# A change to a kernel

A Trainium2 kernel in Tile for eight cores. Each change is traced through the code before it is run; then its result is given, and at the end why.

## The inputs

From the reference program:

~~~python
kernel_name = 'mk_adaln_d1_jaxref_r4_b65933'
~~~

The reference program's inputs, by name, type and shape, before any split over the cores:

~~~text
L0_attn_x: bfloat16 [1, 2048, 512]
L0_attn_Wq: bfloat16 [512, 512]
L0_attn_Wk: bfloat16 [128, 512]
L0_attn_Wv: bfloat16 [128, 512]
L0_attn_Wo: bfloat16 [512, 512]
L0_ffn_router_w: bfloat16 [512, 64]
L0_ffn_router_bias: bfloat16 [64]
L0_ffn_wg: bfloat16 [64, 512, 128]
L0_ffn_wu: bfloat16 [64, 512, 128]
L0_ffn_wd: bfloat16 [64, 128, 512]
L0_ffn_swg: bfloat16 [2, 512, 512]
L0_ffn_swu: bfloat16 [2, 512, 512]
L0_ffn_swd: bfloat16 [2, 512, 512]
L0_c: bfloat16 [1, 512]
L0_wmod: bfloat16 [512, 3072]
~~~

## The kernel

This version passes the check below. Parts that the changes do not touch are left out, as marked.

~~~python
import contextlib
import numpy as np
import ml_dtypes
import concourse.bass as bass
import concourse.tile as tile
from concourse import mybir
BF = mybir.dt.bfloat16
F32 = mybir.dt.float32
F16 = mybir.dt.float16
I32 = mybir.dt.int32
ACT = mybir.ActivationFunctionType
OP = mybir.AluOpType
# ... lines 13 to 15 left out
W = 16
X = 6
WX = 8
BIG = 1024.0
GROUPS = [list(range(8))]
# ... lines 21 to 23 left out
def _tables():
    bf = ml_dtypes.bfloat16
    p = np.arange(128)
    ident = np.eye(128, dtype=np.float32)
# ... lines 28 to 44 left out
        for qt in range(2):
# ... lines 46 to 65 left out
    half = np.broadcast_to(np.concatenate([iw, ix])[None], (128, 1024 + 48 * WX)).astype(np.float16)
# ... lines 67 to 73 left out
def kernel(tc, ins, outs):
# ... lines 75 to 77 left out
    d_shared = nc.inline_tensor(t_shared, name="tab_shared")
# ... lines 79 to 86 left out
    NT = (128 - W) // WX
    with (
        tc.sbuf_pool(name="cst", bufs=1) as cst,
        tc.sbuf_pool(name="wrk", bufs=1) as wrk,
        tc.sbuf_pool(name="rot", bufs=2) as rot,
        tc.psum_pool(name="ps", bufs=1) as ps,
        contextlib.ExitStack() as scopes,
    ):
        att_scope = tc.sbuf_pool(name="att", bufs=1)
        att = att_scope.__enter__()
        def psA(name, dt=F32):
            n = 1024 if dt == F32 else 2048
            return ps.tile([128, n], dt, tag="A", bufs=2, name=name)
        def psB(name, dt=F32):
            n = 512 if dt == F32 else 1024
            return ps.tile([128, n], dt, tag="B", bufs=4, name=name)
        nc.scalar.preload_act_table_set("natural_log_exp_and_others")
        wkr = att.tile([128, 2, 512], BF, name="wkr")
        wqr = att.tile([128, 4, 512], BF, tag="wqr", name="wqr")
        wm = [att.tile([128, 4, 512], BF, name="wm%d" % j) for j in range(6)]
        wmd = ins["L0_wmod"][:, :].rearrange("(p k) n -> p k n", k=4)
        def load_wm(j):
            nc.sync.dma_start(out=wm[j][:], in_=wmd[:, :, j * 512 : (j + 1) * 512])
        xt = att.tile([128, 5, 512], BF, name="xt")
# ... lines 111 to 122 stand in the diff
        load_wm(1)
        nc.sync.dma_start(out=wkr[:, 1, :], in_=ins["L0_attn_Wv"][:, :])
        ident = csh[:, 0:128]
        upper = csh[:, 128:256]
        mlow = csh[:, 256:384]
        mdiag = csh[:, 384:512]
        delta = csh[:, 512:1024]
        ones32 = csh[:, 1024:1056]
        cco = cst.tile([128, 1288], BF, name="cco")
        nc.sync.dma_start(out=cco[:], in_=d_core[bass.ds(pid, 1), :, :].rearrange("o p n -> (o p) n"))
        nc.sync.dma_start(out=csh[:, 128:], in_=d_shared[:, 128:])
# ... lines 134 to 138 left out
        wor = att.tile([128, 4, 512], BF, name="wor")
# ... lines 140 to 146 left out
        rbias = cst.tile([128, 64], BF, name="rbias")
        nc.sync.dma_start(out=rbias[:], in_=ins["L0_ffn_router_bias"][None, :].to_broadcast([128, 64]))
        chf = cst.tile([128, 1024 + 48 * WX], F16, name="chf")
        nc.sync.dma_start(out=chf[:], in_=d_half[:, :])
        iota_w = chf[:, 0:1024]
        iota_x = chf[:, 1024:]
        ce = cst.tile([64, 64 + 48 + NT + 1], F32, name="ce")
        nc.sync.dma_start(out=ce[:], in_=d_e64[:, :])
        blk = ce[:, 0:64]
# ... lines 156 to 164 stand in the diff
        wu = wrk.tile([128, 8, 4, 128], BF, name="wu")
        nc.sync.dma_start(out=wu[:], in_=ins["L0_ffn_wu"][:, :, :].rearrange("e (p k) f -> p e k f", k=4))
        swd = wrk.tile([128, 8, 512], BF, name="swd")
        nc.sync.dma_start(out=swd[:], in_=ins["L0_ffn_swd"][:, :, :].rearrange("s (j p) d -> p (s j) d", p=128))
        scopes.enter_context(
            tc.manual_schedule(
                engines={
                    mybir.EngineType.PE,
                    mybir.EngineType.Activation,
                    mybir.EngineType.DVE,
                    mybir.EngineType.Pool,
# ... lines 176 to 181 stand in the diff
        nc.vector.tensor_copy(cf[:], cT[:])
        ex = wrk.tile([128, 4], F32, name="ex")
        nc.scalar.activation(ex[:], cf[:], ACT.Exp, scale=-1.0)
        nc.vector.tensor_scalar(out=ex[:], in0=ex[:], scalar1=1.0, scalar2=None, op0=OP.add)
# ... lines 186 to 188 left out
        nc.vector.tensor_tensor(out=sc[:], in0=cf[:], in1=rc[:], op=OP.mult)
# ... lines 190 to 192 left out
        def mod_mm(pm, n, j, strided):
            for ch in range(4):
                cols = slice(ch, 512, 4) if strided else slice(ch * 128, ch * 128 + 128)
                for k in range(4):
                    nc.tensor.matmul(
                        pm[:, 8 * n + 2 * ch : 8 * n + 2 * ch + 2],
# ... lines 199 to 203 left out
        def mod_sum(pm, n, name):
            r = wrk.tile([128, 4 * n], F32, name=name)
            nc.vector.tensor_reduce(
                out=r[:], in_=pm[:, 0 : 8 * n].rearrange("p (c t) -> p c t", t=2), axis=AX.X, op=OP.add
# ... lines 208 to 211 left out
        xn = att.tile([128, 5, 512], BF, name="xn")
        def ln1_stats(t):
            st = rot.tile([128, 6], F32, name="st1", bufs=4)
            nc.vector.bn_stats(st[:], xt[:, t, :])
            nc.vector.bn_aggr(mv1[:, t, :], st[:])
        def ln1_rstd(a, b):
            lnv = rot.tile([128, 5], F32, name="lnv")
            nc.scalar.activation(lnv[:, a:b], mv1[:, a:b, 1], ACT.Ln, bias=eps[:])
            nc.scalar.activation(rs1[:, a:b], lnv[:, a:b], ACT.Exp, scale=-0.5)
        def ln1_norm(t, eng):
            eng.tensor_scalar(
# ... lines 223 to 228 stand in the diff
        ln1_stats(0)
        ln1_norm(2, nc.gpsimd)
# ... lines 231 to 253 stand in the diff
            pt = psB("pt_h", BF)
            for t in (2, 3, 0, 1, 4):
                nc.tensor.transpose(pt[:, t * 128 : (t + 1) * 128], xn[:, t, c:512:4], ident)
            ph.append(pt)
        wkT = att.tile([128, 4, 2, 128], BF, name="wkT")
        def wk_transpose(hh):
            pt = psA("pt_wk", BF)
            for c in range(4):
                nc.tensor.transpose(pt[:, c * 128 : (c + 1) * 128], wkr[:, hh, c:512:4], ident)
            nc.scalar.activation(wkT[:, :, hh, :], pt[:, 0:512].rearrange("p (c n) -> p c n", c=4), ACT.Copy)
        wk_transpose(0)
        pm1 = psA("pm1")
# ... lines 266 to 270 left out
        for c in range(4):
            if c % 2 == 0:
                nc.vector.tensor_scalar(
                    out=hT[:, c, :], in0=ph[c][:, 0:640], scalar1=ca[:, c : c + 1], scalar2=m1[:, c : c + 1], op0=OP.mult, op1=OP.add
                )
            else:
                nc.scalar.activation(hT[:, c, :], ph[c][:, 0:640], ACT.Identity, scale=ca[:, c : c + 1], bias=m1[:, c : c + 1])
        kT = att.tile([128, 640], BF, name="kT")
        pk = psA("pk")
# ... lines 280 to 283 left out
        qT = att.tile([128, 4, 256], BF, name="qT")
# ... lines 285 to 303 left out
        R = [att.tile([128, 512], BF, name="R%d" % q) for q in range(2)]
        pT = [att.tile([128, 3, 4, 512], BF, name="pT%d" % q) for q in range(2)]
        pTs = [att.tile([128, 512], BF, name="pTs%d" % q) for q in range(2)]
        x1 = wrk.tile([128, 2, 512], F32, name="x1")
        for qt in range(2):
            nc.gpsimd.memset(mx[qt][:], 0.0)
        def max_unit(qt, u):
            g, k2 = u // 2, u % 2
            pA = psA("pS")
            nmask = 388 if qt == 0 else 260
            base = qt * 128
            def s_mm(c0, c1, k0, start, stop):
                for kk in range(2):
                    r = slice(32 * (2 * k2 + kk), 32 * (2 * k2 + kk) + 32)
                    nc.tensor.matmul(
                        pA[:, kk * 512 + c0 : kk * 512 + c1],
                        lhsT=qT[r, g, base : base + 128],
                        rhs=kT[r, k0 : k0 + c1 - c0],
                        start=start,
                        stop=stop,
                    )
            if qt == 1:
                s_mm(260, 388, base + 128, True, True)
            for kk in range(2):
                nc.tensor.matmul(pA[:, kk * 512 : kk * 512 + nmask], lhsT=ident, rhs=mq[:, qt, 0:nmask], start=True, stop=False)
            s_mm(132, 260 if qt == 1 else 388, base, False, False)
            s_mm(0, 128, base + 256, False, False)
            s_mm(128, 132, 512, False, True)
            c = 64 * k2 + g
            nc.vector.tensor_reduce(
                out=mx[qt][:, c : c + 33 : 32],
                in_=pA[:].rearrange("p (a b) -> p a b", a=2)[:, :, 0:388],
                axis=AX.X,
                op=OP.max,
                negate=True,
            )
        def max_end(qt):
            pt = psB("pt_m", BF)
            nc.tensor.transpose(pt[:, 0:128], mx[qt][:], ident)
            nc.vector.scalar_tensor_tensor(
                out=R[qt][:].rearrange("p (g q) -> p g q", g=4),
                in0=pt[:, None, 0:128].to_broadcast([128, 4, 128]),
                scalar=csh[:, 1056:1057],
                in1=delta.rearrange("p (g q) -> p g q", g=4),
                op0=OP.add,
                op1=OP.mult,
            )
        def exp_unit(qt, u, wide):
            kb, k2 = u // 2, u % 2
            key = (qt + kb) * 128
            var = 1 if qt + kb < 2 else 0
            if wide:
                pA = psA("pST")
                os = [pA[:, 0:512], pA[:, 512:1024]]
            else:
                os = [psB("pSTa")[:], psB("pSTb")[:]]
            for kk in range(2):
                r = slice(32 * (2 * k2 + kk), 32 * (2 * k2 + kk) + 32)
                nc.tensor.matmul(os[kk], lhsT=kT[r, key : key + 128], rhs=qT[r, :, qt * 128 : (qt + 1) * 128], start=True, stop=False)
            for kk in range(2):
                r = slice(32 * (2 * k2 + kk), 32 * (2 * k2 + kk) + 32)
                nc.tensor.matmul(os[kk], lhsT=onesL[r, var, :], rhs=R[qt][r, :], start=False, stop=(kb == 1))
            if kb != 1:
                m = mlow if kb == 0 else mdiag
                for kk in range(2):
                    nc.tensor.matmul(os[kk], lhsT=ident, rhs=m[:, None, :].to_broadcast([128, 4, 128]), start=False, stop=True)
            if wide:
                nc.scalar.activation(pT[qt][:, kb, 2 * k2 : 2 * k2 + 2, :].rearrange("p a b -> p (a b)"), pA[:], ACT.Exp)
            else:
                for kk in range(2):
                    nc.scalar.activation(pT[qt][:, kb, 2 * k2 + kk, :], os[kk], ACT.Exp)
        def sink_unit(qt):
            pB = psB("pSs")
# ... lines 377 to 383 stand in the diff
                nc.tensor.matmul(pB[r, :], lhsT=onesL[r, 0, 0:32], rhs=R[qt][r, :], start=False, stop=False)
            for kv in range(4):
                r = slice(32 * kv, 32 * kv + 32)
                nc.tensor.matmul(
                    pB[r, :], lhsT=ident[r, r], rhs=msink[r, qt, None, :].to_broadcast([32, 4, 128]), start=False, stop=True
                )
            nc.scalar.activation(pTs[qt][:], pB[:], ACT.Exp)
        YZ = {}
        def yz_alloc(qt):
            YZ[qt] = (psB("pY"), psB("pZ"))
        def yz_unit(qt, kb, first, last):
            pY, pZ = YZ[qt]
            for kv in range(4):
                r = slice(32 * kv, 32 * kv + 32)
                if kb < 3:
                    nc.tensor.matmul(pZ[r, :], lhsT=ones32, rhs=pT[qt][:, kb, kv, :], start=first, stop=last)
                else:
                    nc.tensor.matmul(pZ[r, :], lhsT=ones32[r, :], rhs=pTs[qt][r, :], start=first, stop=last)
            for kv in range(4):
                r = slice(32 * kv, 32 * kv + 32)
# ... lines 404 to 410 stand in the diff
            nc.scalar.activation(lz[:], pZ[:], ACT.Ln)
            rec = rot.tile([128, 512], F32, name="rec", bufs=1)
            nc.scalar.activation(rec[:], lz[:], ACT.Exp, scale=-1.0)
            yT = rot.tile([128, 4, 128], BF, name="yT")
            nc.vector.tensor_tensor(out=yT[:].rearrange("p g q -> p (g q)"), in0=pY[:], in1=rec[:], op=OP.mult)
# ... lines 416 to 428 stand in the diff
        m2 = mod_sum(pm2, 2, "m2")
        sg = wrk.tile([128, 8], F32, name="sg")
        nc.gpsimd.tensor_scalar(out=sg[:], in0=m2[:], scalar1=0.0, scalar2=2.0, op0=OP.is_ge, op1=OP.mult)
        nc.gpsimd.tensor_scalar(out=sg[:], in0=sg[:], scalar1=-1.0, scalar2=None, op0=OP.add)
        ab = wrk.tile([128, 8], F32, name="ab")
        nc.gpsimd.tensor_tensor(out=ab[:], in0=m2[:], in1=sg[:], op=OP.mult)
        nc.gpsimd.tensor_scalar(out=ab[:], in0=ab[:], scalar1=0.25, scalar2=None, op0=OP.max)
        gab = wrk.tile([128, 8], F32, name="gab")
        nc.gpsimd.tensor_tensor(out=gab[:], in0=ab[:], in1=sg[:], op=OP.mult)
        woT = att.tile([128, 4, 512], BF, name="woT")
        wop = att.tile([128, 4, 4, 128], BF, tag="wqr", name="wop")
        for t in range(4):
            nc.gpsimd.tensor_scalar(
                out=wop[:, t, :, :].rearrange("p g (v d) -> p g v d", v=4),
                in0=wor[:, t, :].rearrange("p (v g d) -> p g v d", v=4, g=4),
                scalar1=gab[:, t : t + 1],
# ... lines 445 to 466 stand in the diff
        m3 = mod_sum(pm3, 2, "m3")
# ... lines 468 to 474 stand in the diff
            nc.tensor.matmul(
# ... lines 476 to 511 stand in the diff
        h2f = wrk.tile([128, 2, 512], F32, name="h2f")
        h2b = wrk.tile([128, 4, 256], BF, name="h2b")
        lg = wrk.tile([128, 2, 64], F32, name="lg")
# ... lines 515 to 520 left out
        cnt = wrk.tile([64, 2], BF, name="cnt")
        cnta = wrk.tile([64, 8, 2], BF, name="cnta")
        def wo_x1(qt, yT):
            pO = psB("pO")
            for g in range(4):
                nc.tensor.matmul(pO[:], lhsT=yT[:, g, :], rhs=woT[:, g, :], start=(g == 0), stop=(g == 3))
            nc.vector.tensor_tensor(out=x1[:, qt, :], in0=pO[:], in1=xt[:, 2 + qt, :], op=OP.add)
        def ln2(h):
            st = rot.tile([128, 6], F32, name="st2")
            nc.vector.bn_stats(st[:], x1[:, h, :])
            nc.vector.bn_aggr(mv2[:, h, :], st[:])
            lnv = rot.tile([128, 1], F32, name="lnv2")
            nc.scalar.activation(lnv[:], mv2[:, h, 1:2], ACT.Ln, bias=eps[:])
            rs = rot.tile([128, 1], F32, name="rs2")
            nc.scalar.activation(rs[:], lnv[:], ACT.Exp, scale=-0.5)
            nc.vector.tensor_scalar(
                out=xn2[:, h, :], in0=x1[:, h, :], scalar1=mv2[:, h, 0:1], scalar2=rs[:], op0=OP.subtract, op1=OP.mult
            )
            nc.gpsimd.tensor_copy(xn2b[:, h, :], xn2[:, h, :])
        def h2_transpose(h):
            pt = psB("pt_h2")
            for c in range(4):
                nc.tensor.transpose(pt[:, c * 128 : (c + 1) * 128], xn2[:, h, c:512:4], identf[:])
            nc.scalar.activation(h2f[:, h, 0:256], pt[:, 0:256], ACT.Copy)
            nc.vector.tensor_copy(h2f[:, h, 256:512], pt[:, 256:512])
            for c in range(4):
                nc.gpsimd.tensor_scalar(
                    out=h2b[:, c, h * 128 : (h + 1) * 128], in0=h2f[:, h, c * 128 : (c + 1) * 128],
                    scalar1=cb_[:, c : c + 1], scalar2=sb_[:, c : c + 1], op0=OP.mult, op1=OP.add,
                )
        def router(h):
            pl = psB("pl")
            for c in range(4):
                nc.tensor.matmul(pl[:, 0:64], lhsT=h2f[:, h, c * 128 : (c + 1) * 128], rhs=rwm[:, c, :], start=(c == 0), stop=(c == 3))
            nc.vector.tensor_tensor(out=lg[:, h, :], in0=pl[:, 0:64], in1=sbw[:], op=OP.add)
            lb = rot.tile([128, 64], F32, name="lb")
            nc.vector.tensor_tensor(out=lb[:], in0=lg[:, h, :], in1=rbias[:], op=OP.add)
            nc.vector.max(t8[:, h, :], lb[:])
            nc.vector.tensor_scalar(out=sel[:, h, :], in0=lb[:], scalar1=t8[:, h, 3:4], scalar2=None, op0=OP.is_ge)
            prk = psB("prk")
            nc.tensor.matmul(prk[:, 0:64], lhsT=upper, rhs=sel[:, h, :], start=True, stop=True)
            nc.tensor.matmul(prk[0:64, 64:192], lhsT=sel[:, h, :], rhs=upper, start=True, stop=True)
            nc.tensor.matmul(prk[0:64, 192:193], lhsT=sel[:, h, :], rhs=ones32[:, 0:1], start=True, stop=True)
            nc.vector.tensor_copy(rk[:, h, :], prk[:, 0:64])
            nc.vector.tensor_tensor(
                out=O[:, h, :].rearrange("p (w e) -> p w e", w=W),
                in0=rk[:, h, None, :].to_broadcast([128, W, 64]),
                in1=iota_w.rearrange("p (w e) -> p w e", w=W),
                op=OP.is_equal,
            )
            nc.vector.tensor_copy(rkTb[:, h, :], prk[0:64, 64:192])
            nc.vector.tensor_copy(cnt[:, h : h + 1], prk[0:64, 192:193])
        def weights(h):
            nm = rot.tile([128, 1], F32, name="nm")
            nc.vector.tensor_reduce(out=nm[:], in_=lg[:, h, :], axis=AX.X, op=OP.max, negate=True)
            ee = rot.tile([128, 64], F32, name="ee")
            nc.scalar.activation(ee[:], lg[:, h, :], ACT.Exp, bias=nm[:])
            ew = rot.tile([128, 64], F32, name="ew")
            ss = rot.tile([128, 1], F32, name="ss")
            nc.vector.scalar_tensor_tensor(
                out=ew[:], in0=ee[:], scalar=1.0, in1=sel[:, h, :], op0=OP.mult, op1=OP.mult, accum_out=ss[:]
            )
# ... lines 583 to 618 stand in the diff
            else:
                nc.vector.tensor_scalar(
                    out=dst, in0=src, scalar1=cb_[:, ch : ch + 1], scalar2=sb_[:, ch : ch + 1], op0=OP.mult, op1=OP.add
                )
        def dispatch(half, h):
            Ov = O[:, h, :].rearrange("p (w c e) -> p w c e", w=W, c=8)[:, :, :, 4 * half : 4 * half + 4]
            for ch in range(4):
                pd = psB("pd")
                nc.tensor.matmul(pd[:], lhsT=xn2b[:, h, ch:512:4], rhs=Ov, start=True, stop=True)
                evac_mod(
                    XS[half][:, :, h, ch, :].rearrange("p c (w e) -> p w c e", w=W),
                    pd[:].rearrange("p (w c e) -> p w c e", w=W, c=8),
                    ch,
                    ch,
# ... lines 633 to 656 stand in the diff
        ge = wrk.tile([64, 1], F32, name="ge")
        nc.vector.tensor_scalar(out=gj[:], in0=thr, scalar1=mxc[:], scalar2=0.0, op0=OP.is_lt, op1=OP.add, accum_out=ge[:])
        pX = psB("pX0")
# ... lines 660 to 663 left out
        nc.vector.tensor_scalar(
            out=x0[:, 2:3], in0=x0[:, 0:1], scalar1=float(WX), scalar2=float(1 - W - BIG), op0=OP.mult, op1=OP.add
# ... lines 666 to 668 left out
        S = wrk.tile([64, 48], F16, name="S")
        nc.vector.scalar_tensor_tensor(out=S[:], in0=xc, scalar=x0[:, 1:2], in1=Sa[:], op0=OP.is_lt, op1=OP.mult)
        rkT = wrk.tile([64, 256], F16, name="rkT")
        nc.vector.tensor_scalar(out=rkT[:], in0=rkTb[:].rearrange("p h t -> p (h t)"), scalar1=x0[:, 2:3], scalar2=None, op0=OP.add)
        Ox = wrk.tile([128, 2, 48 * WX], BF, name="Ox")
        R2 = wrk.tile([128, 2, 48], F16, name="R2")
        for h in range(2):
            pr2 = psB("pr2")
            nc.tensor.matmul(pr2[:, 0:48], lhsT=rkT[:, h * 128 : (h + 1) * 128], rhs=S[:], start=True, stop=True)
            nc.vector.tensor_copy(R2[:, h, :], pr2[:, 0:48])
            nc.vector.tensor_tensor(
                out=Ox[:, h, :].rearrange("p (w n) -> p w n", w=WX),
                in0=R2[:, h, None, :].to_broadcast([128, WX, 48]),
                in1=iota_x.rearrange("p (w n) -> p w n", w=WX),
# ... lines 683 to 686 left out
        pel = psB("pel")
        nc.tensor.matmul(pel[0:1, 0:48], lhsT=elh[:], rhs=S[:], start=True, stop=True)
        eli = wrk.tile([1, 48], I32, name="eli")
        nc.vector.tensor_copy(eli[:], pel[0:1, 0:48])
        for h in range(2):
            for ch in range(4):
                pd = psB("pdx")
                nc.tensor.matmul(pd[:, 0 : 48 * WX], lhsT=xn2b[:, h, ch:512:4], rhs=Ox[:, h, :], start=True, stop=True)
                evac_mod(
                    XSx[:, :, h, ch, :].rearrange("p c (w e) -> p w c e", w=WX),
                    pd[:, 0 : 48 * WX].rearrange("p (w c e) -> p w c e", w=WX, c=8),
# ... lines 698 to 721 stand in the diff
        OwX = moe.tile([128, 2, X, 128], BF, name="OwX")
        combT = wrk.tile([64, 256], F16, name="combT")
        Wx = wrk.tile([128, 2, 48], BF, name="Wx")
        nc.gpsimd.memset(OwX[:], 0.0)
        for h in range(2):
            nc.vector.tensor_tensor(
                out=Ow[:, h, :, :].rearrange("p e (c w) -> p w c e", c=8),
                in0=O[:, h, :].rearrange("p (w c e) -> p w c e", w=W, c=8),
                in1=comb[:, h, None, :].to_broadcast([128, W, 64]).rearrange("p w (c e) -> p w c e", c=8),
                op=OP.mult,
            )
            pc = psB("pt_c", BF)
            nc.tensor.transpose(pc[0:64, 0:128], comb[:, h, :], ident)
            nc.vector.tensor_copy(combT[:, h * 128 : (h + 1) * 128], pc[0:64, 0:128])
            pw = psB("pwx")
            nc.tensor.matmul(pw[:, 0:48], lhsT=combT[:, h * 128 : (h + 1) * 128], rhs=S[:], start=True, stop=True)
            nc.vector.tensor_copy(Wx[:, h, :], pw[:, 0:48])
            ov = OwX[:, h, :, :].rearrange("p x (c t w) -> p w c x t", c=8, t=2)[:, :, :, :, h]
            nc.vector.tensor_tensor(
                out=ov,
                in0=Ox[:, h, :].rearrange("p (w c x) -> p w c x", w=WX, c=8),
                in1=Wx[:, h, None, :].to_broadcast([128, WX, 48]).rearrange("p w (c x) -> p w c x", c=8),
                op=OP.mult,
            )
            pt = psB("pt_o", BF)
            for e in range(8):
                nc.tensor.transpose(pt[:, e * 128 : (e + 1) * 128], Ow[:, h, e, :], ident)
            nc.scalar.activation(PT[:, h, :, :].rearrange("p e t -> p (e t)"), pt[:], ACT.Copy)
            ptx = psB("pt_ox", BF)
# ... lines 751 to 758 stand in the diff
        def expert_up(u):
            if u < 8:
                half, e4, e = u // 4, u % 4, u
                xv = XR[half][:].rearrange("p r h c (w e) -> p c e (r h) w", e=4)
                pg = psB("pge")
                for ch in range(4):
                    nc.tensor.matmul(pg[:, 0:256], lhsT=wg[:, e, ch, :], rhs=xv[:, ch, e4], start=(ch == 0), stop=(ch == 3))
                for ch in range(4):
                    nc.tensor.matmul(pg[:, 256:512], lhsT=wu[:, e, ch, :], rhs=xv[:, ch, e4], start=(ch == 0), stop=(ch == 3))
                sg = rot.tile([128, 256], BF, name="sge", bufs=3)
                nc.scalar.activation(sg[:], pg[:, 0:256], ACT.Silu)
                ae = rot.tile([128, 2, 8 * W], BF, name="ae", bufs=3)
                nc.vector.tensor_tensor(
                    out=ae[:].rearrange("p h (r w) -> p r h w", r=8),
                    in0=pg[:, 256:512].rearrange("p (r h w) -> p r h w", r=8, h=2),
                    in1=sg[:].rearrange("p (r h w) -> p r h w", r=8, h=2),
                    op=OP.mult,
                )
                acts[u] = (ae, None)
            else:
                xx = u - 8
                ev = nc.tensor.value_load(eli[0:1, bass.ds(ppe * X + xx, 1)], min_val=0, max_val=7)
                xv = XRx[:].rearrange("p r h c (w e) -> p c e (r h) w", e=X)
                pg = psB("pgx")
                for ch in range(4):
# ... lines 784 to 790 left out
                sg = rot.tile([128, 128], BF, name="sgx", bufs=3)
                nc.scalar.activation(sg[:], pg[:, 0:128], ACT.Silu)
                ax = rot.tile([128, 128], BF, name="ax", bufs=3)
                nc.vector.tensor_tensor(out=ax[:], in0=pg[:, 128:256], in1=sg[:], op=OP.mult)
                acts[u] = (ax, ev)
        def expert_down(u):
            a, ev = acts.pop(u)
            py = psA("py")
            if u < 8:
                half, e4 = u // 4, u % 4
                for h in range(2):
                    nc.tensor.matmul(py[:, h * 512 : (h + 1) * 512], lhsT=a[:, h, :], rhs=wd[:, u, :], start=True, stop=True)
                nc.scalar.activation(YS[half][:, e4, :], py[:, 0:512], ACT.Copy)
                nc.vector.tensor_copy(YS[half][:, 4 + e4, :], py[:, 512:1024])
            else:
                xx = u - 8
                nc.tensor.matmul(py[:, 0:512], lhsT=a[:], rhs=wd[:, bass.ds(ev, 1), :].rearrange("p o f -> p (o f)"), start=True, stop=True)
                if xx % 2 == 0:
                    nc.scalar.activation(YSx[:, xx, :], py[:, 0:512], ACT.Copy)
                else:
                    nc.vector.tensor_copy(YSx[:, xx, :], py[:, 0:512])
        back = "R (S w) x d -> S (R w) x d"
        NU = 8 + X
        expert_up(0)
        expert_up(1)
        for u in range(NU):
            if u + 2 < NU:
# ... lines 818 to 827 stand in the diff
            for j in range(8):
                nc.tensor.matmul(pO[:], lhsT=asT[:, j, h * 128 : (h + 1) * 128], rhs=swd[:, j, :], start=(j == 0), stop=(j == 7))
            tmp = rot.tile([128, 512], F32, name="shtmp", bufs=1)
# ... lines 831 to 837 stand in the diff
                for e in range(4):
                    nc.tensor.matmul(
                        pf[h][:], lhsT=PT[:, h, half * 4 + e, :], rhs=YR[half][:, h * 4 + e, :], start=(half == 0 and e == 0), stop=False
                    )
        for h in range(2):
# ... lines 843 to 848 stand in the diff
~~~

## The check

Each version is built for the chip and then run in the instruction-level simulator with its race detector on. The run must end, and the outputs must be finite and agree with the reference within bounds. A version can fail by a data race, a semaphore race, a deadlock, NaN or inf, wrong values, a read of memory that it has not written, or a refusal by the build. The simulator fills memory that was never written with NaN and refuses most reads of bytes that still belong to an earlier tile. Tile gives a tile its slot at its first write; tiles of one tag take their slots in the order in which the code first writes them, while other ready work may be reordered; a deadlock over slots is found when the kernel is built. The race detector takes semaphore waits and drains, with what follows from them, as order. Queue order serves between TensorE's matmuls and transposes, except in the row-tile case below; on another engine it does not order a compute instruction's write after an earlier compute instruction's read, whatever the distance. It also counts as data races, when nothing orders them, two engines on one PSUM bank and 32-partition quadrant, reads included; two matmuls from different row tiles of one tiling mode into one bank and quadrant; and two Pool instructions in which different Q7 cores both read or both write the same 16 partitions, the cores being counted from each operand's start partition. A wait on an engine's compute instruction covers its earlier compute instructions. Most reads of SBUF or PSUM bytes last written under another tensor's name are refused, padding included.

## Change 1, to the kernel above

~~~diff
--- before.py
+++ after.py
@@ -111,12 +111,11 @@
         nc.vector.memset(xt[:, 4, :], 0.0)
         cT = wrk.tile([128, 4], BF, name="cT")
         nc.scalar.dma_start(out=cT[:], in_=ins["L0_c"][0, :].rearrange("(p k) -> p k", k=4))
+        csh = cst.tile([128, 1025 + 32], BF, name="csh")
+        nc.scalar.dma_start(out=csh[:, 0:128], in_=d_shared[:, 0:128])
         nc.sync.dma_start(out=xt[:, 2:4, :], in_=x[0, bass.ds(own, 256), :].rearrange("(t p) d -> p t d", p=128))
         nc.sync.dma_start(out=xt[:, 0:2, :], in_=x[0, bass.ds(halo, 256), :].rearrange("(t p) d -> p t d", p=128))
-        csh = cst.tile([128, 1025 + 32], BF, name="csh")
-        nc.scalar.dma_start(out=csh[:, 0:128], in_=d_shared[:, 0:128])
-        for r in range(4):
-            nc.scalar.dma_start(out=xt[32 * r : 32 * r + 4, 4, :], in_=x[0, 0:4, :])
+        nc.scalar.dma_start(out=xt[0:4, 4, :], in_=x[0, 0:4, :])
         nc.sync.dma_start(out=wqr[:], in_=ins["L0_attn_Wq"][:, :].rearrange("(t p) c -> p t c", p=128))
         nc.sync.dma_start(out=wkr[:, 0, :], in_=ins["L0_attn_Wk"][:, :])
         load_wm(0)
@@ -156,9 +155,9 @@
         xc = ce[:, 64:112]
         thr = ce[:, 112 : 112 + NT]
         elc = ce[:, 112 + NT :]
-        swg = wrk.tile([128, 2, 4, 512], BF, name="swg")
+        swg = wrk.tile([128, 2, 4, 512], BF, tag="swg", name="swg")
         nc.sync.dma_start(out=swg[:], in_=ins["L0_ffn_swg"][:, :, :].rearrange("s (p k) h -> p s k h", k=4))
-        swu = wrk.tile([128, 2, 4, 512], BF, name="swu")
+        swu = wrk.tile([128, 2, 4, 512], BF, tag="swu", name="swu")
         nc.sync.dma_start(out=swu[:], in_=ins["L0_ffn_swu"][:, :, :].rearrange("s (p k) h -> p s k h", k=4))
         wg = wrk.tile([128, 8, 4, 128], BF, name="wg")
         nc.sync.dma_start(out=wg[:], in_=ins["L0_ffn_wg"][:, :, :].rearrange("e (p k) f -> p e k f", k=4))
@@ -176,6 +175,11 @@
                 }
             )
         )
+        zero = cst.tile([128, 512], BF, name="zero")
+        nc.vector.memset(zero[:], 0.0)
+        warm = psB("warm")
+        for _ in range(13):
+            nc.tensor.matmul(warm[:], lhsT=zero[:, 0:128], rhs=zero[:], start=True, stop=True)
         eps = cst.tile([128, 1], F32, name="eps")
         nc.vector.memset(eps[:], 1e-5)
         cf = wrk.tile([128, 4], F32, name="cf")
@@ -223,6 +227,20 @@
                 out=xn[:, t, :], in0=xt[:, t, :], scalar1=mv1[:, t, 0:1], scalar2=rs1[:, t : t + 1],
                 op0=OP.subtract, op1=OP.mult,
             )
+        wqT = att.tile([128, 4, 512], BF, name="wqT")
+        wq_ps = {}
+        def wq_transpose(c):
+            if c % 2 == 0:
+                wq_ps[c // 2] = psA("pt_wq", BF)
+            pt = wq_ps[c // 2]
+            o = (c % 2) * 512
+            for t in range(4):
+                nc.tensor.transpose(pt[:, o + t * 128 : o + (t + 1) * 128], wqr[:, t, c:512:4], ident)
+            nc.scalar.activation(
+                wqT[:, c, :].rearrange("p (g v d) -> p g v d", g=4, v=4),
+                pt[:, o : o + 512].rearrange("p (v g d) -> p g v d", g=4, v=4),
+                ACT.Copy,
+            )
         ln1_stats(2)
         ln1_stats(3)
         ln1_rstd(2, 4)
@@ -231,23 +249,14 @@
         ln1_norm(3, nc.vector)
         ln1_stats(1)
         ln1_rstd(0, 2)
+        ln1_norm(0, nc.gpsimd)
+        wq_transpose(0)
         ln1_stats(4)
+        ln1_norm(1, nc.vector)
         ln1_rstd(4, 5)
-        ln1_norm(0, nc.gpsimd)
-        ln1_norm(1, nc.vector)
         ln1_norm(4, nc.vector)
-        wqT = att.tile([128, 4, 512], BF, name="wqT")
-        for c2 in range(2):
-            pt = psA("pt_wq", BF)
-            for cc in range(2):
-                c = 2 * c2 + cc
-                for t in range(4):
-                    nc.tensor.transpose(pt[:, cc * 512 + t * 128 : cc * 512 + (t + 1) * 128], wqr[:, t, c:512:4], ident)
-                nc.scalar.activation(
-                    wqT[:, c, :].rearrange("p (g v d) -> p g v d", g=4, v=4),
-                    pt[:, cc * 512 : (cc + 1) * 512].rearrange("p (v g d) -> p g v d", g=4, v=4),
-                    ACT.Copy,
-                )
+        for c in range(1, 4):
+            wq_transpose(c)
         hT = att.tile([128, 4, 640], BF, name="hT")
         ph = []
         for c in range(4):
@@ -377,7 +386,7 @@
             for kv in range(4):
                 r = slice(32 * kv, 32 * kv + 32)
                 nc.tensor.matmul(
-                    pB[r, :], lhsT=kT[r, 512 + 32 * kv : 544 + 32 * kv], rhs=qT[r, :, qt * 128 : (qt + 1) * 128], start=True, stop=False
+                    pB[r, :], lhsT=kT[r, 512:544], rhs=qT[r, :, qt * 128 : (qt + 1) * 128], start=True, stop=False
                 )
             for kv in range(4):
                 r = slice(32 * kv, 32 * kv + 32)
@@ -404,7 +413,7 @@
                 if kb < 3:
                     nc.tensor.matmul(pY[r, :], lhsT=V[:, qt + kb, r], rhs=pT[qt][:, kb, kv, :], start=first, stop=last)
                 else:
-                    nc.tensor.matmul(pY[r, :], lhsT=V[r, 4, r], rhs=pTs[qt][r, :], start=first, stop=last)
+                    nc.tensor.matmul(pY[r, :], lhsT=V[r, 4, 0:32], rhs=pTs[qt][r, :], start=first, stop=last)
         def att_out(qt):
             pY, pZ = YZ[qt]
             lz = rot.tile([128, 512], F32, name="lz", bufs=1)
@@ -416,13 +425,27 @@
             return yT
         V = att.tile([128, 5, 128], BF, name="V")
         max_unit(0, 0)
-        max_unit(0, 1)
         wk_b = psB("pt_wv", BF)
         for c in range(4):
             nc.tensor.transpose(wk_b[:, c * 128 : (c + 1) * 128], wkr[:, 1, c:512:4], ident)
         nc.scalar.activation(wkT[:, :, 1, :], wk_b[:, 0:512].rearrange("p (c n) -> p c n", c=4), ACT.Copy)
+        max_unit(0, 1)
         max_unit(0, 2)
+        pv = psB("pv")
+        for t in range(4):
+            for c in range(4):
+                nc.tensor.matmul(
+                    pv[:, t * 128 : (t + 1) * 128], lhsT=hT[:, c, t * 128 : (t + 1) * 128], rhs=wkT[:, c, 1, :], start=(c == 0), stop=(c == 3)
+                )
+        nc.scalar.activation(V[:, 0:4, :].rearrange("p t n -> p (t n)"), pv[:], ACT.Copy)
         max_unit(0, 3)
+        pv4 = psB("pv4")
+        for c in range(4):
+            for kv in range(4):
+                r = slice(32 * kv, 32 * kv + 32)
+                nc.tensor.matmul(pv4[r, 0:32], lhsT=hT[:, c, 512:544], rhs=wkT[:, c, 1, r], start=(c == 0), stop=(c == 3))
+        nc.scalar.activation(V[:, 4, 0:32], pv4[:, 0:32], ACT.Copy)
+        max_unit(0, 4)
         pm2 = psB("pm2")
         mod_mm(pm2, 0, 2, False)
         mod_mm(pm2, 1, 5, True)
@@ -445,22 +468,26 @@
                 scalar2=None,
                 op0=OP.mult,
             )
+        max_unit(0, 5)
         identf = cst.tile([128, 128], F32, name="identf")
         nc.gpsimd.tensor_copy(identf[:], ident)
         rwf = wrk.tile([128, 4, 64], F32, name="rwf")
         nc.gpsimd.tensor_copy(rwf[:], rwb[:])
-        pv = psB("pv")
-        for t in range(4):
-            for c in range(4):
-                nc.tensor.matmul(
-                    pv[:, t * 128 : (t + 1) * 128], lhsT=hT[:, c, t * 128 : (t + 1) * 128], rhs=wkT[:, c, 1, :], start=(c == 0), stop=(c == 3)
-                )
-        nc.scalar.activation(V[:, 0:4, :].rearrange("p t n -> p (t n)"), pv[:], ACT.Copy)
-        pv4 = psB("pv4")
-        for c in range(4):
-            nc.tensor.matmul(pv4[:, 0:128], lhsT=hT[:, c, 512:640], rhs=wkT[:, c, 1, :], start=(c == 0), stop=(c == 3))
-        nc.scalar.activation(V[:, 4, :], pv4[:, 0:128], ACT.Copy)
-        max_unit(0, 4)
+        max_unit(0, 6)
+        max_unit(0, 7)
+        max_end(0)
+        max_unit(1, 0)
+        exp_unit(0, 0, False)
+        max_unit(1, 1)
+        for g in range(4):
+            pt = psB("pt_wo", BF)
+            for t in range(4):
+                nc.tensor.transpose(pt[:, t * 128 : (t + 1) * 128], wop[:, t, g, :], ident)
+            nc.scalar.activation(woT[:, g, :], pt[:, 0:512], ACT.Copy)
+        exp_unit(0, 1, False)
+        max_unit(1, 2)
+        exp_unit(0, 2, False)
+        max_unit(1, 3)
         pm3 = psB("pm3")
         mod_mm(pm3, 0, 3, True)
         mod_mm(pm3, 1, 4, True)
@@ -468,7 +495,20 @@
         sb_ = m3[:, 0:4]
         cb_ = wrk.tile([128, 4], F32, name="cb_")
         nc.vector.tensor_scalar(out=cb_[:], in0=m3[:, 4:8], scalar1=1.0, scalar2=None, op0=OP.add)
-        max_unit(0, 5)
+        exp_unit(0, 3, False)
+        max_unit(1, 4)
+        exp_unit(0, 4, False)
+        max_unit(1, 5)
+        exp_unit(0, 5, False)
+        max_unit(1, 6)
+        sink_unit(0)
+        max_unit(1, 7)
+        yz_alloc(0)
+        yz_unit(0, 0, True, False)
+        max_end(1)
+        yz_unit(0, 1, False, False)
+        yz_unit(0, 2, False, False)
+        yz_unit(0, 3, False, True)
         gb = wrk.tile([128, 512], F32, name="gb")
         pgb = psB("pgb")
         for k in range(4):
@@ -476,36 +516,18 @@
                 pgb[:, k * 128 : (k + 1) * 128], lhsT=gab[:, 4 + k : 5 + k].to_broadcast([128, 128]), rhs=identf[:], start=True, stop=True
             )
         nc.scalar.activation(gb[:].rearrange("p (j k) -> p k j", k=4), pgb[:].rearrange("p (k j) -> p k j", k=4), ACT.Copy)
-        max_unit(0, 6)
-        max_unit(0, 7)
-        for g in range(4):
-            pt = psB("pt_wo", BF)
-            for t in range(4):
-                nc.tensor.transpose(pt[:, t * 128 : (t + 1) * 128], wop[:, t, g, :], ident)
-            nc.scalar.activation(woT[:, g, :], pt[:, 0:512], ACT.Copy)
-        max_end(0)
+        psbw = psB("psbw")
+        for k in range(4):
+            nc.tensor.matmul(
+                psbw[:, 0:64], lhsT=sb_[:, k : k + 1].to_broadcast([128, 128]), rhs=rwf[:, k, :], start=(k == 0), stop=(k == 3)
+            )
+        sbw = wrk.tile([128, 64], F32, name="sbw")
+        nc.vector.tensor_copy(sbw[:], psbw[:, 0:64])
         rwm = wrk.tile([128, 4, 64], F32, name="rwm")
         for k in range(4):
             nc.gpsimd.tensor_scalar(out=rwm[:, k, :], in0=rwf[:, k, :], scalar1=cb_[:, k : k + 1], scalar2=None, op0=OP.mult)
         for i in range(8):
             nc.gpsimd.tensor_tensor(out=wd[:, i, :], in0=wd[:, i, :], in1=gb[:], op=OP.mult)
-        max_unit(1, 0)
-        for u in range(6):
-            exp_unit(0, u, False)
-            max_unit(1, u + 1)
-        sink_unit(0)
-        max_unit(1, 7)
-        psbw = psB("psbw")
-        for k in range(4):
-            nc.tensor.matmul(
-                psbw[:, 0:64], lhsT=sb_[:, k : k + 1].to_broadcast([128, 128]), rhs=rwf[:, k, :], start=(k == 0), stop=(k == 3)
-            )
-        sbw = wrk.tile([128, 64], F32, name="sbw")
-        nc.vector.tensor_copy(sbw[:], psbw[:, 0:64])
-        max_end(1)
-        yz_alloc(0)
-        for kb in range(4):
-            yz_unit(0, kb, kb == 0, kb == 3)
         mv2 = wrk.tile([128, 2, 2], F32, name="mv2")
         xn2 = wrk.tile([128, 2, 512], F32, name="xn2")
         xn2b = wrk.tile([128, 2, 512], BF, name="xn2b")
@@ -583,36 +605,56 @@
             rr = rot.tile([128, 1], F32, name="rr")
             nc.vector.reciprocal(rr[:], ss[:])
             nc.vector.tensor_scalar(out=comb[:, h, :], in0=ew[:], scalar1=rr[:], scalar2=None, op0=OP.mult)
-        def xchg(dst, src, **kw):
-            with tc.collective(replica_groups=GROUPS, shared_outs=[dst], sems=1) as cc:
-                (r,) = cc.sems
-                inc = cc.remote_dma_broadcast_einops(dst, src, remote_sem=r, **kw)
-                cc.wait_inc(r, inc, acquire=[dst])
         yT0 = att_out(0)
         exp_unit(1, 0, True)
         exp_unit(1, 1, True)
         wo_x1(0, yT0)
+        exp_unit(1, 2, True)
         ln2(0)
-        exp_unit(1, 2, True)
         exp_unit(1, 3, True)
+        exp_unit(1, 4, True)
         h2_transpose(0)
-        yz_alloc(1)
-        exp_unit(1, 4, True)
-        yz_unit(1, 0, True, False)
-        router(0)
         exp_unit(1, 5, True)
         sink_unit(1)
+        yz_alloc(1)
+        yz_unit(1, 0, True, False)
+        yz_unit(1, 1, False, False)
+        router(0)
+        yz_unit(1, 2, False, False)
+        yz_unit(1, 3, False, True)
+        yT1 = att_out(1)
         weights(0)
-        yz_unit(1, 1, False, False)
-        yz_unit(1, 3, False, False)
-        yz_unit(1, 2, False, True)
-        yT1 = att_out(1)
-        wo_x1(1, yT1)
-        ln2(1)
         att_scope.__exit__(None, None, None)
         moe = scopes.enter_context(tc.sbuf_pool(name="moe", bufs=1, reuse_waits="tile"))
+        XR = [moe.tile([128, 8, 2, 4, W * 4], BF, name="XR%d" % i) for i in range(2)]
+        XRx = moe.tile([128, 8, 2, 4, WX * X], BF, name="XRx")
         XS = [moe.tile([128, 8, 2, 4, W * 4], BF, tag="XS%d" % i, name="XS%d" % i) for i in range(2)]
-        XR = [moe.tile([128, 8, 2, 4, W * 4], BF, tag="XR%d" % i, name="XR%d" % i) for i in range(2)]
+        XSx = moe.tile([128, 8, 2, 4, WX * X], BF, tag="XSx", name="XSx")
+        YR = [moe.tile([128, 8, 512], BF, name="YR%d" % i) for i in range(2)]
+        YRx = moe.tile([128, X, 512], BF, name="YRx")
+        out_scope = tc.collective(
+            replica_groups=GROUPS, shared_outs=[XR[0][:], XR[1][:], XRx[:], cnta[:]], sems=6
+        )
+        cc = out_scope.__enter__()
+        def xchg(slot, dst, src, **kw):
+            inc = cc.remote_dma_broadcast_einops(dst, src, remote_sem=cc.sems[slot], **kw)
+            cc.wait_inc(cc.sems[slot], inc, acquire=[dst])
+        asT = wrk.tile([128, 8, 256], BF, name="asT")
+        def shared_up(h, j):
+            s, jj = j // 4, j % 4
+            t = slice(h * 128, h * 128 + 128)
+            pg = psB("psh")
+            for ch in range(4):
+                nc.tensor.matmul(
+                    pg[:, 0:128], lhsT=swg[:, s, ch, jj * 128 : (jj + 1) * 128], rhs=h2b[:, ch, t], start=(ch == 0), stop=(ch == 3)
+                )
+            for ch in range(4):
+                nc.tensor.matmul(
+                    pg[:, 128:256], lhsT=swu[:, s, ch, jj * 128 : (jj + 1) * 128], rhs=h2b[:, ch, t], start=(ch == 0), stop=(ch == 3)
+                )
+            sg = rot.tile([128, 128], BF, name="sgs", bufs=3)
+            nc.scalar.activation(sg[:], pg[:, 0:128], ACT.Silu)
+            nc.vector.tensor_tensor(out=asT[:, j, t], in0=pg[:, 128:256], in1=sg[:], op=OP.mult)
         def evac_mod(dst, src, ch, n):
             if n % 2 == 0:
                 nc.scalar.activation(dst, src, ACT.Identity, scale=cb_[:, ch : ch + 1], bias=sb_[:, ch : ch + 1])
@@ -633,24 +675,26 @@
                 )
         def send(half, h):
             xchg(
+                2 * h + half,
                 XR[half][:, :, h].rearrange("p r c n -> p r (c n)"),
                 XS[half][:, :, h].rearrange("p r c n -> p r (c n)"),
                 rearrange="R p S f -> S p R f",
             )
         dispatch(0, 0)
+        wo_x1(1, yT1)
         send(0, 0)
-        h2_transpose(1)
+        ln2(1)
         dispatch(1, 0)
         send(1, 0)
+        h2_transpose(1)
+        for j in range(4):
+            shared_up(0, j)
         router(1)
-        xchg(cnta[:], cnt[:], repeat="R p f -> S p R f")
+        xchg(4, cnta[:], cnt[:], repeat="R p f -> S p R f")
         dispatch(0, 1)
         send(0, 1)
         dispatch(1, 1)
         send(1, 1)
-        weights(1)
-        XSx = moe.tile([128, 8, 2, 4, WX * X], BF, tag="XSx", name="XSx")
-        XRx = moe.tile([128, 8, 2, 4, WX * X], BF, name="XRx")
         mxc = wrk.tile([64, 1], F32, name="mxc")
         nc.vector.tensor_reduce(out=mxc[:], in_=cnta[:].rearrange("p r h -> p (r h)"), axis=AX.X, op=OP.max)
         gj = wrk.tile([64, NT], F32, name="gj")
@@ -698,24 +742,13 @@
                     ch,
                     ch,
                 )
-        xchg(XRx[:].rearrange("p r h c n -> p r (h c n)"), XSx[:].rearrange("p r h c n -> p r (h c n)"), rearrange="R p S f -> S p R f")
-        asT = wrk.tile([128, 8, 256], BF, name="asT")
-        def shared_up(j):
-            s, jj = j // 4, j % 4
-            pg = psB("psh")
-            for ch in range(4):
-                nc.tensor.matmul(
-                    pg[:, 0:256], lhsT=swg[:, s, ch, jj * 128 : (jj + 1) * 128], rhs=h2b[:, ch, :], start=(ch == 0), stop=(ch == 3)
-                )
-            for ch in range(4):
-                nc.tensor.matmul(
-                    pg[:, 256:512], lhsT=swu[:, s, ch, jj * 128 : (jj + 1) * 128], rhs=h2b[:, ch, :], start=(ch == 0), stop=(ch == 3)
-                )
-            sg = rot.tile([128, 256], BF, name="sgs", bufs=3)
-            nc.scalar.activation(sg[:], pg[:, 0:256], ACT.Silu)
-            nc.vector.tensor_tensor(out=asT[:, j, :], in0=pg[:, 256:512], in1=sg[:], op=OP.mult)
+        xchg(5, XRx[:].rearrange("p r h c n -> p r (h c n)"), XSx[:].rearrange("p r h c n -> p r (h c n)"), rearrange="R p S f -> S p R f")
+        out_scope.__exit__(None, None, None)
+        for j in range(4, 8):
+            shared_up(0, j)
         for j in range(8):
-            shared_up(j)
+            shared_up(1, j)
+        weights(1)
         PT = moe.tile([128, 2, 8, 128], BF, name="PT")
         PTx = moe.tile([128, 2, X, 128], BF, name="PTx")
         Ow = moe.tile([128, 2, 8, 128], BF, name="Ow")
@@ -751,8 +784,15 @@
             for xx in range(X):
                 nc.tensor.transpose(ptx[:, xx * 128 : (xx + 1) * 128], OwX[:, h, xx, :], ident)
             nc.scalar.activation(PTx[:, h, :, :].rearrange("p e t -> p (e t)"), ptx[:, 0 : X * 128], ACT.Copy)
-        YR = [moe.tile([128, 8, 512], BF, name="YR%d" % i) for i in range(2)]
-        YRx = moe.tile([128, X, 512], BF, name="YRx")
+        fina = [
+            wrk.tile([128, 8, 512], BF, tag="swg", name="fina0"),
+            wrk.tile([128, 8, 512], BF, tag="swu", name="fina1"),
+        ]
+        cc = scopes.enter_context(
+            tc.collective(
+                replica_groups=GROUPS, shared_outs=[YR[0][:], YR[1][:], YRx[:], fina[0][:], fina[1][:]], sems=5
+            )
+        )
         YS = [moe.tile([128, 8, 512], BF, tag="XS%d" % i, name="YS%d" % i) for i in range(2)]
         YSx = moe.tile([128, X, 512], BF, tag="XSx", name="YSx")
         acts = {}
@@ -818,10 +858,10 @@
                 expert_up(u + 2)
             expert_down(u)
             if u == 3:
-                xchg(YR[0][:], YS[0][:], rearrange=back)
+                xchg(0, YR[0][:], YS[0][:], rearrange=back)
             if u == 7:
-                xchg(YR[1][:], YS[1][:], rearrange=back)
-        xchg(YRx[:], YSx[:], rearrange=back)
+                xchg(1, YR[1][:], YS[1][:], rearrange=back)
+        xchg(2, YRx[:], YSx[:], rearrange=back)
         xs = wrk.tile([128, 2, 512], F32, name="xs")
         for h in range(2):
             pO = psB("pshd")
@@ -831,7 +871,6 @@
             nc.vector.tensor_tensor(out=tmp[:], in0=pO[:], in1=gb[:], op=OP.mult)
             nc.vector.tensor_tensor(out=xs[:, h, :], in0=tmp[:], in1=x1[:, h, :], op=OP.add)
         fin = wrk.tile([128, 2, 512], BF, name="fin")
-        fina = [moe.tile([128, 8, 512], BF, tag="XR%d" % i, name="fina%d" % i) for i in range(2)]
         pf = [psB("pf%d" % h) for h in range(2)]
         for half in range(2):
             for h in range(2):
@@ -843,6 +882,6 @@
             for xx in range(X):
                 nc.tensor.matmul(pf[h][:], lhsT=PTx[:, h, xx, :], rhs=YRx[:, xx, :], start=False, stop=(xx == X - 1))
             nc.vector.tensor_tensor(out=fin[:, h, :], in0=pf[h][:], in1=xs[:, h, :], op=OP.add)
-            xchg(fina[h][:], fin[:, h, :], repeat="R p f -> S p R f")
+            xchg(3 + h, fina[h][:], fin[:, h, :], repeat="R p f -> S p R f")
             ov = out[0, :, :].rearrange("(r t p) d -> t p r d", r=8, p=128)[h]
             nc.sync.dma_start(out=ov, in_=fina[h][:])
~~~

### Trace

1. The diff, hunk by hunk.
- `csh` first DMA moves earlier. `xt[:, 4, :]` receives one 4-row copy instead of four.
- `swg` and `swu` gain tags.
- `zero` (1 KiB, `cst`) and `warm` (tag B) arrive with 13 matmuls.
- `wq_transpose` splits the old loop (tag A), and the LN1 calls interleave.
- Sink keys use `kT[r, 512:544]`, sink values `V[r, 4, 0:32]`, and `pv4` is built in four column tiles.
- `pv`, `pm3`, `pt_wo`, `pgb`, `psbw`, exp and max units are reordered.
- `xchg` now uses one open collective with 6 semaphores, later one with 5.
- The `moe` tile order changes, `att` closes earlier, and `wo_x1(1, yT1)` and `ln2(1)` move behind the close.
- `shared_up` is split by `h`, `weights(1)` moves, and `fina` takes the `swg`/`swu` slots.

2. Warm-up. `nc.vector.memset(zero[:], 0.0)` writes all 512 columns before the matmuls read them. Output is [128, 512] fp32, one bank, all `start=True`, never read. Tag B then goes to four `pt_h` tiles; the reuse of `warm`'s slot is TensorE after TensorE. Closed.

3. Sink rows. Are rows 32 to 127 of `xt[:, 4]` still needed? They stay zero by `nc.vector.memset(xt[:, 4, :], 0.0)`. In `pv4[r, 0:32]`, `hT[:, c, 512:544]` gives M=32 tokens, and `wkT[:, c, 1, r]` gives head `kv`'s 32 columns. For kv=0 the output is partitions 0-31, for kv=2 64-95, for kv=3 96-127. Partition 32*kv+j thus holds token j, head kv, which is what the four copies gave. `kT[r, 512:544]` likewise gives token j at pB row 32*kv+j. The masks through `ident[r, r]` are indexed as before.

4. Accumulation in `pv4`: c is outer and kv inner, so four groups are open in one bank. The Trainium skill's PSUM page says `first_mm` clears bits only over the bank and the quadrants written; each group owns one quadrant. K is 128 in all of them, so there is a single row tile. `V[:, 4, 32:128]` is never written; is it read? For kb<3, `qt + kb` is at most 3, and kb=3 reads only `0:32`. Closed.

5. `wq_transpose`: c=0 allocates A, c=1 fills columns 512-1023 of the same tile, c=2 allocates the next, c=3 closes it. Byte range 0-2047 is one bank, so the ACT read of one half and the PE write of the other need ordering, and Tile's bank tracking supplies it. `ln1_norm(1)` needs `ln1_rstd(0, 2)`, issued before it. `csh[:, 0:128]` is loaded before its use as `ident`.

6. Tag B around attention. `exp_unit(0, *)` takes two slots and releases them after exp. `yz_alloc(0)` then holds `pZ` and `pY`; `pt_m`, `pgb` and `psbw` rotate through the other two. In phase 1, `yz_alloc(1)` holds two while `router(0)` needs `pl` and `prk`, then `att_out(1)` frees the pair. No slot cycle. Producers also precede: `max_end(0)` writes `R[0]` before `exp_unit(0, 0)`, V is filled before `yz_unit(0, 0)`, `m3` and `identf` precede `psbw` and `pgb`, `gab` precedes `wop`, and `wop` precedes `pt_wo`.

7. Collective slots. `2 * h + half` gives 0, 1, 2, 3; count is 4; `XSx` is 5; sems=6. Second scope: 0, 1, 2, 3, 4 with sems=5. Within its scope each semaphore serves one exchange, each wait names the increment returned by its own send, and the closure reads the rebound `cc`. The first scope exits before the second enters. All cores run the same order.

8. `fina` is 8*512*2 = 8192 bytes, as is `swg` (2*4*512*2). Could a peer write it while `swg` is read? The last readers are `shared_up(1, j)`, all before the second collective, whose `shared_outs` names `fina`. Its ready signal therefore has no later reader to wait for.

9. The pool close. `att_scope.__exit__` now stands before `wo_x1(1, yT1)`, which reads `woT[:, g, :]` and `xt[:, 3, :]`, both `att` tiles. Does `moe` overwrite them first? Suppose both pools lay tiles out in creation order from the same base:
- `att`: wkr 0-2048, wqr to 6144, six wm to 30720, xt 30720-35840.
- `moe`: XR0 0-8192, XR1 to 16384, XRx to 22528, XS0 to 30720, XS1 30720-38912.
Only XS1 meets `xt`. XR0, XR1, XRx and XS0, which go live before `wo_x1(1)`, end exactly at its first byte.

10. `woT` in the same layout: after xt, wor to 39936, xn to 45056, wqT 49152, wkT 51200, hT 56320, kT 57600, qT 59648, R 61696, pT 86272, pTs 88320, V 89600, then woT, plus whatever omitted lines add. `moe` totals 22528 + 22528 (XS, XSx) + 22528 (YR, YRx) + 14336 (PT, PTx, Ow, OwX) = 81920. It does not reach `woT`.

11. Is XS1's first write ordered after the `xt` read? Program order: `dispatch(0, 0)` writes XS0, `wo_x1(1)` reads `xt` on DVE, `ln2(1)` follows, `dispatch(1, 0)` writes XS1. On ACT, ln2's `Ln` waits for DVE's `bn_aggr`, which is later than the `xt` read, and the first XS1 evacuation on ACT follows `Ln`. On DVE, the `xn2` op waits for ACT's `rs`, which itself waited for DVE past that read. Both writers are ordered, even without the release edge; with `reuse_waits="tile"` and releases that depend on all accessors the edge exists as well. No cycle: XS0 and the XR ready signal wait on no tile read by `wo_x1(1)`.

12. Would the builder refuse an access to a tile of a closed pool? No printed line shows such a refusal, and the Trainium skill does not say. This remains a risk that the code cannot settle.

13. `shared_up(0, j)` reads `h2b[:, ch, 0:128]`, written by `h2_transpose(0)`; h=1 runs after `h2_transpose(1)`. Its two groups in one bank run one after the other, so the second `start` clears only finished bits. Every `asT[:, j, t]` is written before the final `swd` matmuls. `weights(1)` still precedes `comb`'s reads. `send(half, 0)` reads h=0 slices while `dispatch(half, 1)` writes h=1 slices, which are disjoint.

14. Weighing. The riskiest access is `xt[:, 2 + qt, :]` and `woT` read after `att` closes. It is covered by the `ln2(1)` chain before `dispatch(1, 0)` and by the `moe` order that puts XR, XRx and XS0 below `xt`. No certain fault was found, so the forecast is a pass, with the closed-pool access as the main doubt.

Verdict before the run: it passes the check (chance of passing: 66 in 100).

### Result

The version deadlocked.

~~~text
concourse.bass_interp.DeadlockException: Deadlock detected!
Tile pO_1038 (needed by I-1039, InstMatmult from kernel.py::548) is waiting for a slot of tag 'B' of pool 'ps' (bufs=4); all of that tag's slots are held by pd_1026, pd_1029, pd_1032, pd_1035.
If the tiles on a line above must be live at the same time, raise bufs= for their tag or give some of them another tag.
Core 0, ins I-1009, BassTilePoolBoundary (release boundary of pool att) from kernel.py::627 deadlocked waiting for instruction I-1039, InstMatmult from kernel.py::548 to complete in instruction I-1009
Core 0, ins I-1009, BassTilePoolBoundary (release boundary of pool att) from kernel.py::627 deadlocked waiting for instruction I-1041, InstMatmult from kernel.py::548 to complete in instruction I-1009
Core 0, ins I-1009, BassTilePoolBoundary (release boundary of pool att) from kernel.py::627 deadlocked waiting for instruction I-1043, InstTensorTensor from kernel.py::549 to complete in instruction I-1009
Core 0, ins I-1009, BassTilePoolBoundary (release boundary of pool att) from kernel.py::627 deadlocked waiting for instruction I-1833, BassTileRelease from test.py::544 to start in instruction I-1009
Core 0, ins I-1009, BassTilePoolBoundary (release boundary of pool att) from kernel.py::627 deadlocked waiting for instruction I-1907, BassTileRelease from test.py::544 to start in instruction I-1009
Core 0, ins I-1010, BassTilePoolBoundary (alloc boundary of pool moe) from kernel.py::628 deadlocked waiting for instruction I-1009, BassTilePoolBoundary (release boundary of pool att) from kernel.py::627 to start in instruction I-1010
Core 0, ins I-1023, InstRemoteDMABroadca
~~~

## Trying a fix

The message, cut at `InstRemoteDMABroadca`, shows a cycle. `pO_1038` in `wo_x1(1, yT1)` waits for a tag B slot; `dispatch(0, 0)` holds all four with `pd_1026`, `pd_1029`, `pd_1032` and `pd_1035`. Their evacuations write `XS[0]` in `moe`, behind alloc boundary I-1010, which waits for `att`'s release boundary I-1009. That waits for I-1039, I-1041 and I-1043, the matmuls and add that read `woT` and `xt`. The change set it off by moving `wo_x1(1, yT1)` behind `att_scope.__exit__` and `dispatch(0, 0)`. A repair can put the last `att` readers before the close. Moving only that call supplies this and keeps the early `dispatch(0, 0)`; more slots would leave `att` tiles in use after their pool closes. `ln2(1)` and the later printed calls touch no `att` tile.

~~~diff
--- before.py
+++ after.py
@@ -625,4 +625,5 @@
         yT1 = att_out(1)
         weights(0)
+        wo_x1(1, yT1)
         att_scope.__exit__(None, None, None)
         moe = scopes.enter_context(tc.sbuf_pool(name="moe", bufs=1, reuse_waits="tile"))
@@ -682,5 +683,4 @@
             )
         dispatch(0, 0)
-        wo_x1(1, yT1)
         send(0, 0)
         ln2(1)
~~~

`pO` now takes its slot before any `pd`; `pY` and `pZ` are freed by `att_out(1)`, and router tiles by their copies. The release boundary then waits only for earlier work, so `moe` opens and the four `pd` tiles drain. The patch adds no tile and no byte. What remains is a fault that the deadlock hid, most likely in the long collective scopes, the early ready signals or `fina` in the `swg` and `swu` slots. Chance of passing: 80 in 100.

The patched version passed the check.

The run confirms that moving the one call ends the deadlock; the patched version was not run on a chip. The fault that the forecast feared did not show. The patch cures the fault for the check and gives up placing `wo_x1(1, yT1)` behind `dispatch(0, 0)`, which still precedes `ln2(1)`. The code also offers the line before `weights(0)`, untried. No run tested the change's other hunks alone.

## Why change 1 failed

Two rules decide the case. Tiles of one tag are first written in code order, as stated with the check, so `pO` comes after the four tiles of `dispatch(0, 0)`. From the message, `moe` opens only once `att` is wholly released, and that release waits for readers placed behind the close, despite `reuse_waits="tile"`.

The kernel before the change ran `wo_x1(1, yT1)` and `ln2(1)` before the close.

On a chip. The build stops while the instructions are being ordered, so no program exists and nothing reaches a chip.

The trace in hindsight. Step 11 went wrong: "No cycle: XS0 and the XR ready signal wait on no tile read by `wo_x1(1)`." It judged the waits tile by tile, on the layout that step 9 merely supposed. The sums of steps 9 and 10 recount correctly under that layout, except that step 10 lists `wkT` before `hT` although the code creates `hT` first, which leaves the offsets after the two unchanged, and that it leaves out the two `mx` tiles between `qT` and `R`, so its offsets from `R` on are 512 bytes too low. But the message prints no addresses: the opening of `moe` waits for the whole release of `att`.

Step 6 counted tag `B` only up to `att_out(1)` and wrote "No slot cycle". It left out the loop `for ch in range(4)` in `dispatch`, which takes `psB("pd")` four times against `bufs=4`, and the tile after those.

Step 12 asked whether the builder refuses an access after a close, not what that access makes the close wait for. Step 14 named the right reads and accepted the wrong cover. The patched version moves those reads back before the close and leaves the order of the `moe` tiles alone.

To carry over. When a call that reads or writes a pool's tiles moves behind that pool's close, count the slots of every tag it needs against the work placed before it. If those slots are freed only by writes into the pool opened next, the build can deadlock, and an estimate that the SBUF byte ranges of the tiles do not meet does not exclude it.
